# A change to a kernel

A Trainium2 kernel in raw Bass for eight cores. Each change is traced through the code before it is run; then its result is given, and at the end why.

## The kernel

This version passes the check below. Parts that the changes do not touch are left out, as marked.

~~~python
import math
import numpy as np
import ml_dtypes
import concourse.bass as bass
import concourse.mybir as mybir
from concourse.bass_utils import run_bass_kernel_spmd
F32 = mybir.dt.float32
BF16 = mybir.dt.bfloat16
I32 = mybir.dt.int32
AF = mybir.ActivationFunctionType
ALU = mybir.AluOpType
AX = mybir.AxisListType
S = 2048
DM = 2048
H = 16
NOPE = 128
RD = 64
VD = 128
QL = 768
KVL = 512
HID = 5632
NQ = 1024
# ... lines 23 to 35 left out
UNITS = 24
NU = H * UNITS
KRING = 3
LOOK = 2
LAG = 3
PRING = 6
ORDER = ((0, 0), (0, 1), (0, 2), (0, 3), (0, 4), (1, 0), (0, 5), (1, 1), (0, 6), (1, 2), (0, 7), (1, 3),
         (1, 8), (1, 9), (1, 10), (1, 11), (1, 4), (1, 12), (1, 5), (1, 13), (1, 6), (1, 14), (1, 7), (1, 15))
FIRST = (0, 5)
# ... lines 45 to 50 stand in the diff
C_MID = float(np.float32(2 * np.pi - C_HI))
C_LO = float(np.float64(2 * np.pi) - np.float64(C_HI) - np.float64(np.float32(C_MID)))
INV2PI = float(1.0 / (2 * np.pi))
LOG1E4_32 = float(np.log(10000.0) / 32.0)
class Count:
    def __init__(self, nc, name, table):
        self.guard = nc.semaphore(name)
        self.h = self.guard.__enter__()
        self.name, self.table, self.n = name, table, 0
    def up(self, *key, by=1):
        self.n += by
        self.table[(self.name,) + key] = self.n
        return self.h, by
    def dma(self, *key):
        return self.up(*key, by=16)
    def also(self, *key):
        self.table[(self.name,) + key] = self.n
    def at(self, *key):
        return self.h, self.table.get((self.name,) + key, 1)
    def now(self):
        return self.h, self.n
class Alloc:
# ... lines 73 to 83 left out
    def sb(self, name, shape, dt, side=None):
        return self.put(name, self.nc.sbuf_tensor("%s__%d" % (name, self.k), shape, dt, side=side))
    def ps(self, name, shape, dt=F32):
        return self.put(name, self.nc.psum_tensor("%s__%d" % (name, self.k), shape, dt))
    def free(self, *names):
        for name in sorted(names, key=lambda n: -self.order[n]):
            self.guards.pop(name).__exit__(None, None, None)
            self.order.pop(name)
class Mem:
    pass
def dram(nc):
# ... lines 95 to 97 left out
    d.x_own = inp("x_own", [NQ, DM])
    d.x_oth = inp("x_oth", [NQ, DM])
    d.pos = inp("pos", [128, NT])
    d.second = inp("second", [128, 1])
    d.w_kvr = inp("w_kvr", [128, 16, KVL + RD])
    d.w_cq = inp("w_cq", [128, 16, QL])
    d.g_q_b = inp("g_q_b", [128, QL])
    d.g_kv_b = inp("g_kv_b", [128, KVL])
# ... lines 106 to 108 left out
    d.w_uv = inp("w_uv", [128, 4, H * VD])
    d.w_o = inp("w_o", [H * VD, DM])
# ... lines 111 to 116 left out
    d.y_out = nc.dram_tensor("y", [NQ, DM], F32, kind="ExternalOutput").ap()
    d.x1_scr = nc.dram_tensor("x1_scr", [NQ, DM], F32, kind="Internal").ap()
    return d
def memory(nc):
    al, m = Alloc(nc), Mem()
    m.al = al
    sb, ps = al.sb, al.ps
    def at(name, shape, dt, kb):
        return nc.alloc_sbuf_tensor_at(name, shape, dt, offset=BASE + int(kb * 1024))
    m.iden = sb("iden", [128, 128], BF16)
    m.pick = sb("pick", [128, 255], BF16)
    m.mask = sb("mask", [128, 128], BF16)
    m.ones16 = sb("ones16", [64, 16], BF16)
    m.rec = [sb("rec%d" % i, [128, 2, 2], F32) for i in range(2)]
    m.epsln = sb("epsln", [128, 1], F32)
    m.epsrms = sb("epsrms", [128, 1], F32)
    m.sgate_c = sb("sgate_c", [128, NH], F32)
    m.sup_c = sb("sup_c", [128, NH], F32)
    m.pos = sb("pos", [128, NT], F32)
    m.second = sb("second", [128, 1], F32)
    m.invf = sb("invf", [128, 32], F32)
    m.invfr = sb("invfr", [128, 32], F32)
# ... lines 139 to 149 stand in the diff
    m.gq = at("gq", [128, QL], F32, 159)
    m.idif = at("idif", [128, 128], F32, 46)
    m.mdif = at("mdif", [128, 64], F32, 46.5)
    m.v = at("v", [128, H, 16, VD + 1], BF16, -0.5)
    m.wo_sb = at("wo_sb", [128, 16, DM], BF16, 0)
    m.kvT = at("kvT", [128, 4, S], BF16, 64)
    m.kpe = at("kpe", [65, S], BF16, 80)
    m.cqT = at("cqT", [128, 6, NQ], BF16, 84)
# ... lines 158 to 161 left out
    m.wuv = at("wuv", [128, 4, H * VD], BF16, 124)
    m.h = [at("h%d" % i, [128, DM], BF16, 164 + 4 * i) for i in range(2)]
    m.hT = [at("hT%d" % i, [128, 16, 128], BF16, 172 + 4 * i) for i in range(2)]
    m.gkv = at("gkv", [128, KVL], F32, 198)
    m.wkvr = at("wkvr", [128, 16, KVL + RD], BF16, 180)
    m.qa = at("qa", [128, 32, 32], F32, 152)
    m.qb = at("qb", [128, 32, 32], F32, 156)
    m.qr = [at("qr%d" % i, [128, H, 2, 32], BF16, 160 + 2 * i) for i in range(2)]
    m.qrs = [at("qrs%d" % i, [128, H, RD], BF16, 164 + 2 * i) for i in range(2)]
    m.qsq = [at("qsq%d" % i, [128, 512], BF16, 96 + 2 * i) for i in range(2)]
    m.q = at("q", [128, H, NQ], BF16, 136)
    m.qpe = at("qpe", [65, H, NQ], BF16, 168)
# ... lines 174 to 186 stand in the diff
    m.stg = [at("stg%d" % i, [128, 1024], I32, 168 + 4 * i) for i in range(STG)]
    m.b12 = at("b12", [128, 1024], BF16, 184)
    m.b21 = at("b21", [128, 1024], BF16, 186)
    m.wc = [at("wc%d" % i, [128, 1024], BF16, 188 + 2 * i if i < 2 else 156 + 2 * i if i < 6 else 180 + 2 * i if i < 10 else 64)
            for i in range(SLOTS)]
    m.c5 = [at("c5%d" % i, [128, 512], F32, 66 + 2 * i) for i in range(2)]
    m.c2 = at("c2", [128, 512], F32, 70)
    m.c1 = at("c1", [128, 512], F32, 72)
    m.c3 = at("c3", [128, 512], F32, 74)
    m.gate = at("gate", [128, 2, NQ], BF16, 76)
    m.act = [at("act%d" % i, [128, NQ], BF16, 2 * i if i < 32 else 136 + 2 * (i - 32)) for i in range(NH)]
# ... lines 198 to 201 left out
    m.ps_h = ps("ps_h", [128, 16, 128], BF16)
    m.ps_kv = ps("ps_kv", [128, 512])
    m.ps_v = [ps("ps_v%d" % i, [128, 512]) for i in range(2)]
    m.ps_cq = ps("ps_cq", [128, 1024])
    m.ps_t = ps("ps_t", [128, 8, 128], BF16)
    al.free("ps_t", "ps_cq", "ps_v1", "ps_v0", "ps_kv", "ps_h")
    m.ps_nq = ps("ps_nq", [128, 1024])
    m.ps_q = [ps("ps_q%d" % i, [128, 512]) for i in range(2)]
    m.ps_qp = ps("ps_qp", [128, 32, 32])
    m.ps_qt = ps("ps_qt", [64, 16, 128], BF16)
    al.free("ps_qt", "ps_qp")
# ... lines 213 to 228 stand in the diff
        self.every = []
        def c(name):
            self.every.append(Count(nc, name, table))
            return self.every[-1]
        self.pe, self.dve, self.act, self.pool = c("pe_done"), c("dve_done"), c("act_done"), c("pool_done")
        self.pos_in, self.gkv_in, self.small = c("pos_in"), c("gkv_in"), c("small_in")
        self.x_in = [c("x_in%d" % i) for i in range(6)]
# ... lines 236 to 257 left out
def head_of(u):
    return u // UNITS
def slot_of(u):
    return ORDER[u % UNITS][0]
def block_of(u):
    return ORDER[u % UNITS][1]
def first_of(u):
    return u % UNITS in FIRST
def last_of(u):
    return u % UNITS in LAST
def pass_of(u):
    return 2 * head_of(u) + slot_of(u)
def last_unit(p):
    return p // 2 * UNITS + LAST[p % 2]
# ... lines 272 to 277 left out
def key_step(i):
    return KEY_STEPS.index(i % UNITS) if head_of(i) < H - LOOK and i % UNITS in KEY_STEPS else None
def norm_step(i):
    return NORM_STEPS.index(i % UNITS) if head_of(i) < H - LOOK and i % UNITS in NORM_STEPS else None
def turn_step(i):
    if i % UNITS == TURN_STEPS[0]:
        return 2 * head_of(i)
    if i >= UNITS and i % UNITS == TURN_STEPS[1] - UNITS:
# ... lines 286 to 294 stand in the diff
    return {PEN: ("pe sums", n), KEYS: ("k", h, n), NORMS: ("k sums", h)}[kind]
def sync_program(e, d, m, s):
    def rows(n):
        src = d.x_oth if n < 8 else d.x_own
        e.dma_start(out=m.x[x_slot(n)][:, :], in_=src[(n % 8) * 128:(n % 8 + 1) * 128, :]).then_inc(*s.x_in[x_slot(n)].dma(n))
    rows(0)
    e.dma_start(out=m.pos[:, :], in_=d.pos).then_inc(*s.pos_in.dma("positions"))
    rows(1)
    e.dma_start(out=m.gkv[:, :], in_=d.g_kv_b).then_inc(*s.gkv_in.dma("g kv"))
    for n in range(2, NT):
        if 4 <= n < 8:
            e.wait_ge(*s.act.at("h", n - 4))
        elif n >= 10:
# ... lines 308 to 313 left out
    for h in range(H):
        e.wait_ge(*s.dve.at("bound", h))
        e.dma_start(out=m.qpe[64:65, h, :], in_=m.bnd[h:h + 1, :]).then_inc(*s.bound_in.dma(h))
    sync_second(e, d, m, s)
def gpsimd_program(e, d, m, s):
# ... lines 319 to 339 left out
    for t in range(8):
        b = t % 2
        e.wait_ge(*s.dve.at("q products", t))
        if t >= 2:
            e.wait_ge(*s.pe.at("q turned", t - 2))
            e.wait_ge(*s.act.at("q pe squares", t - 2))
        e.tensor_tensor(m.qr[b][:, :, 0, :], qa[:, :, 0, :], qb[:, :, 1, :], ALU.subtract).then_inc(*pool.up("q lower", t))
        e.tensor_tensor(m.qr[b][:, :, 1, :], qa[:, :, 1, :], qb[:, :, 0, :], ALU.add).then_inc(*pool.up("q rotated", t))
    def key_weights(g):
        e.dma_start(out=m.wuk[g % 2][:, :, :], in_=d.w_uk[g, :, :, :]).then_inc(*s.wuk_in[g % 2].dma(g))
    e.wait_ge(*s.pe.at("q pe", 7))
    key_weights(0)
    e.wait_ge(*s.act.at("h", 7))
# ... lines 353 to 362 stand in the diff
        h, a0 = head_of(i), start_of(i)
        if is_masked(i):
            z0 = a0 // 128 * 128
            e.wait_ge(*s.act.at("exp", i))
            e.tensor_tensor(m.p[:, i % PRING, z0:a0 + 64], m.p[:, i % PRING, z0:a0 + 64], m.mask[:, 64 + z0 - a0:128],
                            ALU.mult).then_inc(*pool.up("masked", i))
        if i % UNITS == 4:
# ... lines 370 to 377 left out
    out_rows(H - 2)
    out_rows(H - 1)
    gpsimd_second(e, d, m, s)
def tensor_program(t, d, m, s):
    pe = s.pe
    def turn(n):
# ... lines 384 to 389 left out
        for c in range(16):
            i = t.transpose(m.ps_h[:, c, :], m.h[n % 2][:, c * 128:(c + 1) * 128], m.iden[:, :])
            if c in (7, 15):
                i.then_inc(*pe.up("turned", n, c // 8))
    def project_kv(n):
# ... lines 395 to 398 left out
        for c in range(16):
            if n == 0 and c % 4 == 0:
                t.wait_ge(*s.wkvr_in[c // 4].at("kvr"))
            i = t.matmul(kv_bank(m, n)[:, :], m.hT[n % 2][:, c, :], m.wkvr[:, c, 0:KVL], start=(c == 0), stop=(c == 15))
        i.then_inc(*pe.up("kv", n))
    def project_rest(n):
# ... lines 405 to 415 left out
        for c in range(16):
            i = t.matmul(m.ps_cq[:, QL:QL + RD], hT[:, c, :], m.wkvr[:, c, KVL:KVL + RD], start=(c == 0), stop=(c == 15))
        i.then_inc(*pe.up("projected", n))
    def turn_kv(n):
# ... lines 420 to 423 left out
        elif n:
            t.wait_ge(*s.act.at("kvT", n - 1))
        for c in range(4):
            t.transpose(m.ps_t[:, c, :], m.kvn[n % 2][:, c * 128:(c + 1) * 128], m.iden[:, :])
        t.transpose(m.ps_t[0:64, 4, :], m.kvn[n % 2][:, KVL:KVL + RD], m.iden[:, :]).then_inc(*pe.up("kv turned", n))
    def turn_cq(n):
        t.wait_ge(*s.dve.at("cq", n))
        t.wait_ge(*s.dve.at("kvT", n))
        for c in range(6):
            i = t.transpose(m.ps_t[:, c, :], m.cqn[n % 2][:, c * 128:(c + 1) * 128], m.iden[:, :])
# ... lines 434 to 485 left out
    def turn_queries(n):
# ... lines 487 to 490 left out
        for h in range(H):
            i = t.transpose(m.ps_qt[:, h, :], rows[:, h, :], m.iden[:, :])
        i.then_inc(*pe.up("q turned", n))
    def query_half(h, n):
# ... lines 495 to 497 left out
            if h < 8:
                if h:
                    t.wait_ge(*(s.act if n else s.dve).at("q", j - 2))
                elif n:
                    t.wait_ge(*s.dve.at("v", 62))
            elif h < 10:
                if h == 8:
                    t.wait_ge(*(s.act if n else s.dve).at("q", j - 2))
                else:
                    t.wait_ge(*s.dve.at("q products", 7))
            else:
                t.wait_ge(*(s.act if n else s.dve).at("q", j - 4))
            for c in range(6):
                i = t.matmul(m.ps_q[n if h < 8 else j % 4][:, :], m.wq[1 + h // 8][:, c, (h % 8) * 128:(h % 8 + 1) * 128],
# ... lines 512 to 521 stand in the diff
            t.wait_ge(*s.wuk_in[g % 2].at(g))
        for c in range(4):
            i = t.matmul(out, m.wuk[g % 2][:, c, (h % 4) * 128:(h % 4 + 1) * 128], m.kvT[:, c, n * 512:(n + 1) * 512],
                         start=(c == 0), stop=(c == 3))
        i.then_inc(*pe.up("k", h, n))
    def key_norms(h, n, out, squares):
        t.wait_ge(*s.dve.at("k squares", h, n))
        r = 127 - 32 * n - h
        t.matmul(out, m.pick[:, r:r + 128], squares, start=(n == 0), stop=(n == 3)).then_inc(*pe.up("k norms", h, n))
    def first_task(j):
        kind, h, n = TASKS[j]
        out = m.ps_k[j % 2][:, :]
        if j >= 2:
            t.wait_ge(*s.dve.at(*task_event(j - 2)))
        else:
# ... lines 537 to 543 stand in the diff
            for k in range(4):
                key_norms(h, k, out, m.first_sq[k][:, :])
    for n in range(8):
        rotated_part(n)
        query_half(n, 0)
        query_half(n, 1)
        if n:
            query_norms(n - 1)
            turn_queries(n - 1)
    turn_queries(7)
    for h in range(8, H):
        j = 2 * (h - TASK_HEAD)
        query_half(h, 0)
# ... lines 557 to 568 stand in the diff
            h, sl, kc, a0 = head_of(i), slot_of(i), block_of(i), start_of(i)
            if i % UNITS == 0:
                t.wait_ge(*s.bound_in.at(h))
            if i >= 3:
                t.wait_ge(*s.act.at("exp", i - 3))
            t.matmul(m.ps_s[i % 3][:, a0:512], m.kno[h % KRING][:, kc * 128:(kc + 1) * 128],
                     m.q[:, h, sl * 512 + a0:(sl + 1) * 512], start=True, stop=False)
            t.matmul(m.ps_s[i % 3][:, a0:512], m.kpe[:, kc * 128:(kc + 1) * 128],
# ... lines 577 to 580 left out
        hk = head_of(i) + LOOK
        n = key_step(i)
        if n is not None:
            if n or hk > LOOK:
                t.wait_ge(*(s.dve.at("k", hk, n - 1) if n else s.dve.at("k sums", hk - 1)))
            project_keys(hk, n, m.ps_f[:, :])
        n = norm_step(i)
        if n is not None:
            if n == 0:
                t.wait_ge(*s.dve.at("k", hk, 3))
            key_norms(hk, n, m.ps_f[:, :], m.ksq[n][:, :])
        if i < LAG:
            continue
        u = i - LAG
        h, kc, a0, b = head_of(u), block_of(u), start_of(u), slot_of(u)
        t.wait_ge(*ready(s, u))
        if u == 0:
            t.wait_ge(*s.pool.at("column of ones"))
        if first_of(u):
# ... lines 600 to 605 stand in the diff
                            m.v[:, h, kc, :], start=first_of(u) and j % 2 == 0, stop=last_of(u) and j == 3,
                            skip_group_check=True)
        i_mm.then_inc(*pe.up("values", u))
    tensor_second(t, d, m, s)
def turn_context(t, m, s, p):
    t.wait_ge(*s.dve.at("ctx rows", p))
    for j in range(4):
        c = 256 * (j // 2 * 4 + 3) + j % 2 * 128
        i = t.transpose(m.ps_cx[p % 2][:, :, :].rearrange("p b c -> p (b c)").bitcast(BF16)[:, c:c + 128],
                        m.cxn[p % 2][:, j * 128:(j + 1) * 128], m.iden[:, :])
    i.then_inc(*s.pe.up("ctx turned", p))
def vector_program(v, d, m, s):
# ... lines 618 to 620 left out
    v.memset(m.ones16[:, :], 1.0).then_inc(*dve.up("ones"))
    v.memset(m.mask[:, 0:64], 0.0).then_inc(*dve.up("mask zeros"))
    v.memset(m.pick[:, :], 0.0).then_inc(*dve.up("zeros"))
    v.memset(m.epsln[:, :], LN_EPS).then_inc(*dve.up("eps"))
    v.memset(m.epsrms[:, :], RMS_EPS).then_inc(*dve.up("eps"))
    v.memset(m.kpe[64:65, :], 1.0).then_inc(*dve.up("ones row"))
# ... lines 627 to 629 left out
    v.tensor_scalar(m.iden[:, :], m.idif[:, :], 0.0, None, ALU.is_equal).then_inc(*dve.up("identity"))
    v.wait_ge(*s.act.at("freq"))
    v.wait_ge(*s.pos_in.at("positions"))
    for n in range(NT):
        v.tensor_scalar(m.ta[:, n, :], m.invf[:, :], m.pos[:, n:n + 1], None, ALU.mult).then_inc(*dve.up("angle"))
    after()
    v.tensor_scalar(m.tk[:, :, :], m.ta[:, :, :], INV2PI, None, ALU.mult).then_inc(*dve.up("turns"))
# ... lines 637 to 640 left out
    for part in (C_HI, C_MID, C_LO):
        after()
        v.tensor_scalar(m.t1[:, :, :], m.tk[:, :, :], part, None, ALU.mult).then_inc(*dve.up("part"))
# ... lines 644 to 647 left out
    def stats(n):
        st = m.st[n % 3]
# ... lines 650 to 652 left out
        for j in range(4):
            v.bn_stats(st[:, 6 * j:6 * j + 6], m.x[x_slot(n)][:, j * 512:(j + 1) * 512]).then_inc(*dve.up("stats", n, j))
        after()
        v.bn_aggr(st[:, 24:26], st[:, 0:24]).then_inc(*dve.up("var", n))
        v.wait_ge(*s.act.at("dev", n))
        v.reciprocal(st[:, 27:28], st[:, 26:27]).then_inc(*dve.up("rdev", n))
        after()
        v.tensor_scalar(st[:, 28:29], st[:, 24:25], st[:, 27:28], -1.0, ALU.mult, ALU.mult).then_inc(*dve.up("shift", n))
# ... lines 661 to 665 left out
    def kv_rows(n):
# ... lines 667 to 672 left out
        v.scalar_tensor_tensor(m.kvn[n % 2][:, 0:KVL], kv_bank(m, n)[:, :], rs[:, 4:5], m.gkv[:, :],
                               ALU.mult, ALU.mult).then_inc(*dve.up("kv", n))
    def rotate_key(n):
        v.wait_ge(*(s.act.at("cq dev", n) if n >= 8 else s.pe.at("projected", n)))
        kr = m.ps_cq[:, QL:QL + RD].rearrange("p (two f) -> p two f", two=2)
        v.tensor_tensor(m.ra[:, 0:2, :], kr, m.cos[:, n, :].unsqueeze(1).to_broadcast([128, 2, 32]), ALU.mult).then_inc(*dve.up("k cos", n))
        v.tensor_tensor(m.ra[:, 2:4, :], kr, m.sin[:, n, :].unsqueeze(1).to_broadcast([128, 2, 32]), ALU.mult).then_inc(*dve.up("k sin", n))
        after()
        v.tensor_sub(m.kvn[n % 2][:, KVL:KVL + 32], m.ra[:, 0, :], m.ra[:, 3, :]).then_inc(*dve.up("k lower", n))
        v.tensor_add(m.kvn[n % 2][:, KVL + 32:KVL + 64], m.ra[:, 1, :], m.ra[:, 2, :]).then_inc(*dve.up("k rotated", n))
    def cq_rows(n):
# ... lines 684 to 688 left out
        v.scalar_tensor_tensor(m.cqn[n % 2][:, :], m.ps_cq[:, 0:QL], rs[:, 5:6], m.gq[:, :],
                               ALU.mult, ALU.mult).then_inc(*dve.up("cq", n))
# ... lines 691 to 704 left out
    v.tensor_scalar(m.tk[:, :, :], m.tk[:, :, :], 2.0, None, ALU.mult).then_inc(*dve.up("sine 2"))
    v.tensor_scalar(m.t2[:, :, :], m.t1[:, :, :], -2.0, 1.0, ALU.mult, ALU.add).then_inc(*dve.up("cosine 2"))
# ... lines 707 to 711 left out
    v.tensor_scalar(m.sin[:, :, :], m.t1[:, :, :], 2.0, None, ALU.mult).then_inc(*dve.up("sin"))
    v.tensor_scalar(m.cos[:, :, :], m.t2[:, :, :], -2.0, 1.0, ALU.mult, ALU.add).then_inc(*dve.up("cos"))
    for n in range(8):
# ... lines 715 to 720 left out
        if n == 7:
            v.wait_ge(*s.small.at("constants"))
            v.tensor_scalar(m.mask[64:128, 64:128], m.mdif[64:128, :], 0.0, m.second[64:128, 0:1], ALU.mult, ALU.add).then_inc(*dve.up("mask"))
# ... lines 724 to 750 left out
    def query_sums(n):
        v.wait_ge(*s.act.at("q pe squares", n))
        v.reduce_sum(m.qsf[:, n % 2, :], m.qrs[n % 2][:, :, :], AX.X).then_inc(*dve.up("q pe sums of", n))
        after()
        v.tensor_copy(m.qs[:, n, :], m.qsf[:, n % 2, :]).then_inc(*dve.up("q pe sums", n))
# ... lines 756 to 758 left out
    for n in range(8):
# ... lines 760 to 762 left out
        v.tensor_tensor(m.qa[:, :, :], m.ps_qp[:, :, :], m.cos[:, 8 + n, :].unsqueeze(1).to_broadcast([128, 32, 32]),
                        ALU.mult).then_inc(*dve.up("q cos", n))
        v.tensor_tensor(m.qb[:, :, :], m.ps_qp[:, :, :], m.sin[:, 8 + n, :].unsqueeze(1).to_broadcast([128, 32, 32]),
                        ALU.mult).then_inc(*dve.up("q products", n))
# ... lines 767 to 769 left out
    query_sums(7)
    def key_rows(h, n, ps):
        v.wait_ge(*s.pe.at("k", h, n))
        v.tensor_copy(m.kno[h % KRING][:, n * 512:(n + 1) * 512], ps).then_inc(*dve.up("k", h, n))
    def key_squares(h, n, out):
        after()
        v.tensor_tensor(out, m.kno[h % KRING][:, n * 512:(n + 1) * 512], m.kno[h % KRING][:, n * 512:(n + 1) * 512],
# ... lines 777 to 783 stand in the diff
        for n in range(1, 4):
            v.tensor_copy(m.kmx[0:16, n:n + 1], m.kmx[32 * n:32 * n + 16, 0:1]).then_inc(*dve.up("k max", h, n))
    def bound(h):
        k2, z, r, w = [m.kmx[0:16, 16 + i:17 + i] for i in range(4)]
        after()
        v.reduce_max(k2, m.kmx[0:16, 0:4], AX.X).then_inc(*dve.up("k max of", h))
        after()
        v.tensor_scalar(z.bitcast(I32), k2.bitcast(I32), 0.5, ROOT_BITS, ALU.mult, ALU.add).then_inc(*dve.up("root guess", h))
        after()
        v.reciprocal(r, z).then_inc(*dve.up("over guess", h))
        after()
        v.scalar_tensor_tensor(w, k2, r, z, ALU.mult, ALU.add).then_inc(*dve.up("root", h))
# ... lines 796 to 804 stand in the diff
        if kind == PEN:
            v.wait_ge(*s.pe.at("pe sums", n))
            v.tensor_copy(m.pen[32 * n:32 * n + 16, :], ps[0:16, :]).then_inc(*dve.up("pe sums", n))
        elif kind == KEYS:
            key_rows(h, n, ps[:, :])
# ... lines 810 to 815 stand in the diff
        if h == 8:
            v.wait_ge(*s.pe.at("q", 15))
            v.memset(m.pen[:, :], 0.0).then_inc(*dve.up("pe zeros"))
            after()
# ... lines 820 to 827 stand in the diff
        v.reciprocal(m.rec[p % 2][:, :, :], cx[:, :, :, VD]).then_inc(*dve.up("one over sum", p))
        after()
        if p >= 2:
            v.wait_ge(*s.pe.at("ctx turned", p - 2))
        v.tensor_tensor(m.cxn[p % 2][:, :].rearrange("p (b t c) -> p b t c", b=2, t=2), cx[:, :, :, 0:VD],
                        m.rec[p % 2][:, :, :].unsqueeze(3).to_broadcast([128, 2, 2, VD]), ALU.mult).then_inc(*dve.up("ctx rows", p))
    def context_columns(p):
        h, sl = p // 2, p % 2
        v.wait_ge(*s.pe.at("ctx turned", p))
        v.tensor_copy(m.q[:, h, sl * 512:(sl + 1) * 512].rearrange("p (b c) -> p b c", b=2),
                      m.ps_cx[sl][:, :, :].rearrange("p b c -> p (b c)").bitcast(BF16).rearrange("p (b c) -> p b c", b=2)[:, :, 768:1024]
                      ).then_inc(*dve.up("ctx", p))
    for i in range(NU + LAG):
        hk = head_of(i) + LOOK
# ... lines 842 to 844 left out
        n = key_step(i)
        if n is not None:
            key_rows(hk, n, m.ps_f[:, :])
        if i >= LAG and last_of(i - LAG):
            normalise(pass_of(i - LAG))
        if n is not None:
            key_squares(hk, n, m.ksq[n][:, :])
# ... lines 852 to 858 stand in the diff
    off, c0 = (64, n * 256) if n < 8 else (0, (n - 8) * 256)
    e.wait_ge(*s.pe.at("kv turned", n))
    copy(m.kvT[:, :, c0:c0 + 256].rearrange("p c (b k) -> p c b k", b=2)[:, :, :, off:off + 64],
         m.ps_t[:, 0:4, :].rearrange("p c (b k) -> p c b k", b=2)).then_inc(*count.up("kvT rows", n))
    copy(m.kpe[0:64, c0:c0 + 256].rearrange("p (b k) -> p b k", b=2)[:, :, off:off + 64],
         m.ps_t[0:64, 4, :].rearrange("p (b k) -> p b k", b=2)).then_inc(*count.up("kvT", n))
def scalar_program(a, d, m, s):
# ... lines 866 to 869 left out
    a.activation(m.invf[:, :], m.invfr[:, :], AF.Exp, scale=-LOG1E4_32).then_inc(*act.up("freq"))
    a.wait_ge(*s.dve.at("reduced"))
    a.activation(m.tk[:, :, :], m.ta[:, :, :], AF.Sin, scale=0.25).then_inc(*act.up("sine"))
    def deviation(n):
        st = m.st[n % 3]
        a.wait_ge(*s.dve.at("var", n))
        a.activation(st[:, 26:27], st[:, 25:26], AF.Sqrt, bias=m.epsln[:, 0:1]).then_inc(*act.up("dev", n))
    def normalise(n):
        st = m.st[n % 3]
# ... lines 879 to 881 left out
        a.activation(m.h[n % 2][:, :], m.x[x_slot(n)][:, :], AF.Identity, bias=st[:, 28:29], scale=st[:, 27:28]).then_inc(*act.up("h", n))
# ... lines 883 to 889 left out
    def kv_root(n):
# ... lines 891 to 894 left out
        a.activation(m.kvn[n % 2][:, 0:KVL], kv_bank(m, n)[:, :], AF.Square, accum_out=rs[:, 0:1]).then_inc(*act.up("kv squares", n))
        after()
        a.activation(rs[:, 2:3], rs[:, 0:1], AF.Sqrt, scale=1.0 / KVL, bias=m.epsrms[:, 0:1]).then_inc(*act.up("kv dev", n))
    def cq_root(n):
# ... lines 899 to 902 left out
        a.activation(m.cqn[n % 2][:, :], m.ps_cq[:, 0:QL], AF.Square, accum_out=rs[:, 1:2]).then_inc(*act.up("cq squares", n))
        after()
        a.activation(rs[:, 3:4], rs[:, 1:2], AF.Sqrt, scale=1.0 / QL, bias=m.epsrms[:, 0:1]).then_inc(*act.up("cq dev", n))
# ... lines 906 to 915 left out
    a.activation(m.t2[:, :, :], m.t1[:, :, :], AF.Sqrt, bias=1.0, scale=-1.0).then_inc(*act.up("trig"))
# ... lines 917 to 943 left out
    def rotated_squares(n):
        a.wait_ge(*s.pool.at("q rotated", n))
        if n >= 2:
            a.wait_ge(*s.dve.at("q pe sums", n - 2))
        a.activation(m.qrs[n % 2][:, :, :], m.qr[n % 2][:, :, :, :].rearrange("p h two f -> p h (two f)"),
                     AF.Square).then_inc(*act.up("q pe squares", n))
# ... lines 950 to 952 left out
    def query_rows(h):
        a.wait_ge(*s.pe.at("q", 2 * h + 1))
        a.activation(m.q[:, h, 512:1024], m.ps_q[1 if h < 8 else (2 * h + 1) % 4][:, :], AF.Copy).then_inc(*act.up("q", 2 * h + 1))
        for n in (1, 0):
# ... lines 957 to 960 left out
            if h:
                a.wait_ge(*s.pe.at("q norms", h - 1, n))
            a.activation(m.qsq[n][:, :], m.q[:, h, n * 512:(n + 1) * 512], AF.Square).then_inc(*act.up("q squares", h, n))
    for n in range(8):
        if n:
            rotated_squares(n - 1)
        query_rows(n)
        if n:
            rotated_columns(n - 1)
    rotated_squares(7)
# ... lines 971 to 990 stand in the diff
B22, B12, B11, B21 = range(4)
M5, M3, M1, M2, M4, M6, M7 = range(7)
NM = NH
OUT = {"c12": (0, 1), "c21": (1, 0), "c22": (1, 1), "c11": (0, 0)}
BANKS_Y = (4, 5, 6, 7, 2, 3, 0, 1)
def piece_cast(s, n):
# ... lines 997 to 999 left out
def product_bank(m, i, r):
    return m.ps_m[(5 * i + {M6: M3, M7: M1}.get(r, r)) % 8]
def sync_second(e, d, m, s):
# ... lines 1003 to 1014 left out
    for tt in range(8):
        b = tt % 2
        if tt >= 2:
            e.wait_ge(*s.act.at("ln2 h", tt - 2))
            e.wait_ge(*s.x1_out[b].at(tt - 2))
        else:
            e.wait_ge(*s.pe.at("k", H - 1, 3))
        e.dma_start(out=m.x1t[b][:, :], in_=d.x_own[tt * 128:(tt + 1) * 128, :]).then_inc(*s.xr_in[b].dma("ln2", tt))
# ... lines 1023 to 1026 left out
def gpsimd_second(e, d, m, s):
    for tt in range(8):
        e.wait_ge(*s.dve.at("x1", tt, 3))
        e.dma_start(out=d.x1_scr[tt * 128:(tt + 1) * 128, :], in_=m.x1t[tt % 2][:, :]).then_inc(*s.x1_out[tt % 2].dma(tt))
# ... lines 1031 to 1034 left out
    for ds in range(4):
        for tt in range(8):
            i = ds * 8 + tt
# ... lines 1038 to 1042 left out
            e.dma_start(out=m.x1r[b][:, :],
                        in_=d.x1_scr[tt * 128:(tt + 1) * 128, ds * 512:(ds + 1) * 512]).then_inc(*s.x1_in[b].dma(i))
    for i in range(28, 32):
        b = i % 4
        e.wait_ge(*s.dve.at("y", i))
        e.dma_start(out=d.y_out[(i % 8) * 128:(i % 8 + 1) * 128, 1536:2048], in_=m.y1[b][:, :]).then_inc(*s.y_out[b].dma(i))
    for i in range(28, 32):
        e.wait_ge(*s.y_out[i % 4].at(i))
def o_bank(tt, ds):
    return (tt * 4 + ds) % 6
# ... lines 1053 to 1063 stand in the diff
    def out_part(n, c):
        tt, ds = n // 4, n % 4
        return t.matmul(m.ps_o[n % 6][:, :], m.q[:, c, tt * 128:(tt + 1) * 128],
                        m.wo_sb[:, c, ds * 512:(ds + 1) * 512], start=(c == 0), stop=(c == 15))
    for n in range(6):
        if n == 4:
            t.wait_ge(*s.dve.at("ctx", 2 * H - 2))
# ... lines 1071 to 1076 left out
    turn_context(t, m, s, 2 * H - 1)
# ... lines 1078 to 1080 left out
                t.wait_ge(*s.dve.at("ctx", 2 * c))
                t.wait_ge(*s.wo_in[c].at("o"))
            i = out_part(n, c)
        i.then_inc(*pe.up("o", n // 4, n % 4))
    t.wait_ge(*s.dve.at("ctx", 2 * H - 1))
    for n in range(6, 32):
        t.wait_ge(*s.dve.at("x1", (n - 6) // 4, (n - 6) % 4))
# ... lines 1088 to 1094 stand in the diff
            t.wait_ge(*s.act.at("cast", 4 * i + (B22 if r == M5 else B11)))
        else:
            t.wait_ge(*s.dve.at("mix", i, r))
        n = 5 * i + r - 8
        if r == M6:
            t.wait_ge(*s.dve.at("c12", i))
        elif r == M7:
            t.wait_ge(*s.dve.at("c22 part", i))
        elif n >= 0:
            if n % 5 == M5:
                t.wait_ge(*s.act.at("c5", n // 5))
            elif n % 5 == M3:
                t.wait_ge(*s.dve.at("c22", n // 5))
            elif n % 5 == M1:
                t.wait_ge(*s.dve.at("c11", n // 5))
            elif n % 5 == M2:
# ... lines 1111 to 1125 left out
    t.wait_ge(*s.dve.at("left read", 7))
    product(0, M2)
    t.wait_ge(*s.act.at("right", 7))
# ... lines 1129 to 1140 left out
    for ds in range(4):
        g0 = PIECES + ds * 22
        def part(s0, s1, tt):
            for sec in range(s0, s1):
                for j in range(2):
                    hc = sec * 2 + j
                    i = t.matmul(m.ps_y[BANKS_Y[tt]][:, :], m.act[hc][:, tt * 128:(tt + 1) * 128],
# ... lines 1148 to 1151 left out
        for tt in range(8):
            if ds:
                t.wait_ge(*s.dve.at("y", (ds - 1) * 8 + tt))
            elif tt == 0:
                t.wait_ge(*s.dve.at("c11", NM - 2))
            elif tt == 3:
                t.wait_ge(*s.act.at("c5", NM - 1))
            elif tt == 4:
                t.wait_ge(*s.act.at("c2", NM - 1))
            elif tt == 5:
                t.wait_ge(*s.dve.at("c21", NM - 1))
            elif tt == 6:
                t.wait_ge(*s.dve.at("c22", NM - 1))
            elif tt == 7:
# ... lines 1166 to 1170 left out
        for sec in range(4, 18):
            t.wait_ge(*s.dve.at("cast", g0 + sec))
            for j in range(2):
                hc = sec * 2 + j
                for tt in range(8):
                    i = t.matmul(m.ps_y[BANKS_Y[tt]][:, :], m.act[hc][:, tt * 128:(tt + 1) * 128],
# ... lines 1177 to 1180 left out
        if ds == 0:
            t.wait_ge(*s.dve.at("act", NM - 1, "c11"))
        for tt in range(8):
            part(18, 22, tt).then_inc(*pe.up("y", ds * 8 + tt))
        for sec in range(18, 22):
            pe.also("used", g0 + sec)
def vector_second(v, d, m, s):
# ... lines 1188 to 1198 left out
    def left_first(tt):
        half, cols = tt // 4, slice(tt % 4 * 128, (tt % 4 + 1) * 128)
        turned, x11 = m.ps_t2[:, 0:8, :], m.xc[M3][:, :, cols]
        v.wait_ge(*s.pe.at("h2 turned", tt, 0))
        if half == 0:
            v.tensor_copy(x11, turned).then_inc(*dve.up("left read", tt))
        else:
            v.tensor_sub(m.xc[M6][:, :, cols], turned, x11).then_inc(*dve.up("left less", tt))
    def left_rest(tt):
        half, cols = tt // 4, slice(tt % 4 * 128, (tt % 4 + 1) * 128)
        turned = m.ps_t2[:, 0:8, :]
        x11, x22, less = m.xc[M3][:, :, cols], m.xc[M4][:, :, cols], m.xc[M7][:, :, cols]
        v.wait_ge(*s.act.at("right", tt))
        if half == 0:
            v.wait_ge(*dve.at("left read", tt))
            v.tensor_add(m.xc[M5][:, :, cols], x11, less).then_inc(*dve.up("tok sum", tt))
            return
        v.tensor_add(m.xc[M1][:, :, cols], x11, x22).then_inc(*dve.up("cross sum", tt))
        v.tensor_add(m.xc[M2][:, :, cols], turned, x22).then_inc(*dve.up("left read", tt))
        v.tensor_sub(less, less, x22).then_inc(*dve.up("cross less", tt))
    def blend(i, r):
# ... lines 1220 to 1229 left out
        elif r >= 2:
            v.wait_ge(*s.pe.at("o", 7, 3))
            if r >= 6 or i:
                v.wait_ge(*s.pe.at("h2 turned", 7, 1))
        v.tensor_tensor(slot(m, i, r)[:, :], x[:, :], y[:, :], op).then_inc(*dve.up("mix", i, r))
    def gated(i, which, c):
# ... lines 1236 to 1241 left out
        v.scalar_tensor_tensor(m.act[hc][:, a * 512:(a + 1) * 512], c[:, :], m.sup_c[:, hc:hc + 1],
                               m.gate[:, b, a * 512:(a + 1) * 512], ALU.mult, ALU.mult).then_inc(*dve.up("act", i, which))
    for tt in range(8):
        b = tt % 2
        st = m.st2[b]
        for ds in range(4):
            v.wait_ge(*s.pe.at("o", tt, ds))
            if ds == 0:
                v.wait_ge(*s.xr_in[b].at("ln2", tt))
            xp = m.x1t[b][:, ds * 512:(ds + 1) * 512]
# ... lines 1252 to 1267 stand in the diff
    blend(0, M1)
    left_rest(7)
    blend(0, M4)
    blend(0, M6)
    blend(0, M7)
    for i in range(NM):
        c5 = m.c5[i % 2]
# ... lines 1275 to 1313 left out
    for ds in range(4):
        for sec in range(22):
            n = PIECES + ds * 22 + sec + AHEAD
            if n < PIECES + 88:
                cast(n)
        for tt in range(8):
            i = ds * 8 + tt
# ... lines 1321 to 1324 left out
            v.tensor_mul(m.y1[b][:, :], m.ps_y[BANKS_Y[tt]][:, :], m.sdbc[:, ds * 512:(ds + 1) * 512]).then_inc(*dve.up("scaled", i))
# ... lines 1326 to 1328 left out
def scalar_second(a, d, m, s):
    act = s.act
    def right(tt):
        a.wait_ge(*s.pe.at("h2 turned", tt, 1))
        out = m.xc[M7] if tt < 4 else m.xc[M4]
        a.activation(out[:, :, tt % 4 * 128:(tt % 4 + 1) * 128], m.ps_t2[:, 8:16, :], AF.Copy).then_inc(*act.up("right", tt))
    def cast(i, j):
# ... lines 1336 to 1343 left out
        elif j == B21:
# ... lines 1345 to 1347 left out
        else:
# ... lines 1349 to 1355 left out
            elif i:
                a.wait_ge(*s.pe.at("h2 turned", 7, 1))
            elif r == M2:
                a.wait_ge(*s.pe.at("o", 7, 3))
        a.activation(out[:, :], m.stg[n % STG][:, :], AF.Copy, bias=-128.0).then_inc(*act.up("cast", n))
    def silu(i, which, c):
        if i % 2:
            return
        ta, b = OUT[which]
        a.wait_ge(*s.dve.at(which, i))
        if i:
            a.wait_ge(*s.dve.at("act", i - 1, which))
        a.activation(m.gate[:, b, ta * 512:(ta + 1) * 512], c[:, :], AF.Silu,
                     scale=m.sgate_c[:, i + b:i + b + 1]).then_inc(*act.up("silu", i, which))
# ... lines 1370 to 1384 stand in the diff
    right(7)
    cast(0, B21)
    for i in range(NM):
        c5 = m.c5[i % 2]
        a.wait_ge(*s.pe.at("m", i, M5))
        if i >= 2 and i % 2:
            a.wait_ge(*s.dve.at("act", i - 2, "c11"))
        elif i >= 2:
# ... lines 1393 to 1405 left out
        elif i:
# ... lines 1407 to 1411 left out
def lay_out(table):
    nc = bass.Bass("TRN2", target_bir_lowering=False)
    d, m, s = dram(nc), memory(nc), Signals(nc, table)
# ... lines 1415 to 1422 left out
def build_nc():
    table = {}
    lay_out(table)
    return lay_out(table)
# ... lines 1427 to 1433 left out
def kernel(**inputs):
# ... lines 1435 to 1438 left out
    w_uq = f("L0_attn_w_uq").reshape(QL, H, NOPE + RD)
    w_kr = f("L0_attn_w_kr")
    w = {
        "w_kvr": rows_of(np.concatenate([f("L0_attn_w_dkv"), w_kr], axis=1), 16),
        "w_cq": rows_of(f("L0_attn_w_dq"), 16),
        "w_uq_pe": rows_of(np.ascontiguousarray(w_uq[:, :, NOPE:]).reshape(QL, H * RD), 6),
# ... lines 1445 to 1462 left out
    strips = np.arange(S).reshape(16, 2, 64)
    for core in range(8):
# ... lines 1465 to 1474 left out
    y = np.empty((4, S, DM), dtype=np.float32)
    for core in range(8):
# ... lines 1477 to 1479 left out
~~~

## The check

Each version is built for the chip and then run in the instruction-level simulator with its race detector on. The run must end, and the outputs must be finite and agree with the reference within bounds. A version can fail by a data race, a semaphore race, a deadlock, NaN or inf, wrong values, a read of memory that it has not written, or a refusal by the build. The simulator fills memory that was never written with NaN and refuses most reads of bytes that still belong to an earlier tile. The race detector takes semaphore waits and drains, with what follows from them, as order. Queue order serves between TensorE's matmuls and transposes, except in the row-tile case below; on another engine it does not order a compute instruction's write after an earlier compute instruction's read, whatever the distance. It also counts as data races, when nothing orders them, two engines on one PSUM bank and 32-partition quadrant, reads included; two matmuls from different row tiles of one tiling mode into one bank and quadrant; and two Pool instructions in which different Q7 cores both read or both write the same 16 partitions, the cores being counted from each operand's start partition. A wait on an engine's compute instruction covers its earlier compute instructions. Most reads of SBUF or PSUM bytes last written under another tensor's name are refused, padding included.

## Change 1, to the kernel above

~~~diff
--- before.py
+++ after.py
@@ -45,6 +45,7 @@
 LAST = (10, 23)
 KEY_STEPS = (2, 7, 12, 17)
 NORM_STEPS = (20, 21, 22, 23)
+BOUND_STEP = 8
 TURN_STEPS = (16, 30)
 ROOT_BITS = float(0x1FBD1DF5)
 C_HI = 6.28125
@@ -139,11 +140,12 @@
     m.st = [sb("st%d" % i, [128, 32], F32) for i in range(3)]
     m.st2 = [sb("st2%d" % i, [128, 32], F32) for i in range(2)]
     m.rs = [sb("rs%d" % i, [128, 8], F32) for i in range(2)]
+    m.warm = sb("warm", [128, 1], F32)
     m.qs = sb("qs", [128, 8, 16], BF16)
     m.qsf = sb("qsf", [128, 2, 16], F32)
     m.kmx = sb("kmx", [128, 32], F32)
     m.ra = sb("ra", [128, 4, 32], F32)
-    m.kvn = [sb("kvn%d" % i, [128, KVL + RD], BF16) for i in range(2)]
+    m.kvn = [at("kvn%d" % i, [128, KVL + RD], BF16, -2.75 + 1.125 * i) for i in range(2)]
     m.x = [at("x%d" % i, [128, DM], F32, 8 * i if i < 4 else 140 + 8 * (i - 4)) for i in range(6)]
     m.ta, m.tk, m.t1, m.t2 = [at("trig%d" % i, [128, NT, 32], F32, 32 + 2 * i) for i in range(4)]
     m.cqn = [at("cqn%d" % i, [128, QL], BF16, 156 + 1.5 * i) for i in range(2)]
@@ -174,13 +176,14 @@
     m.kno = [at("kno%d" % i, [128, S], BF16, 108 + 4 * i if i < 2 else 88) for i in range(KRING)]
     m.pen = at("pen", [128, 512], F32, 116)
     m.sums = at("sums", [128, 512], F32, 118)
-    m.bnd = at("bnd", [16, NQ], BF16, 120)
+    m.bnd = at("bnd", [16, NQ], BF16, -2.5)
+    m.kpe_sq = at("kpe_sq", [64, S], BF16, 164)
     m.first_sq = [at("first_sq%d" % i, [128, 512], BF16, 104 + i) for i in range(4)]
     m.wuk = [at("wuk%d" % i, [128, 4, 512], BF16, 100 + 4 * i) for i in range(2)]
     m.ksq = [at("ksq%d" % i, [128, 512], BF16, 84 + i) for i in range(4)]
     m.p = at("p", [128, PRING, 512], BF16, 92)
-    m.cxn = [at("cxn%d" % i, [128, 512], BF16, 98 + i) for i in range(2)]
-    m.qn = at("qn", [16, NQ], F32, 132)
+    m.cxn = [at("cxn%d" % i, [128, 512], BF16, 124 + i) for i in range(2)]
+    m.qn = [at("qn%d" % i, [16, NQ], F32, 120 + 12 * i) for i in range(2)]
     m.x1t = [at("x1t%d" % i, [128, DM], F32, 64 + 8 * i) for i in range(2)]
     m.h2 = [at("h2%d" % i, [128, DM], BF16, 192 + 4 * i) for i in range(2)]
     m.xc = [at("xc%d" % i, [128, 8, 512], BF16, 80 + 8 * i) for i in range(7)]
@@ -213,16 +216,21 @@
     m.ps_q += [ps("ps_q%d" % i, [128, 512]) for i in (2, 3)]
     m.ps_k = [ps("ps_k%d" % i, [128, 512]) for i in range(2)]
     al.free("ps_k1", "ps_k0", "ps_q3", "ps_q2", "ps_q1", "ps_q0", "ps_nq")
+    m.ps_cx = [None, ps("ps_cx1", [128, 2, 512])]
     m.ps_s = [ps("ps_s%d" % i, [128, 512]) for i in range(3)]
     m.ps_f = ps("ps_f", [128, 512])
-    m.ps_cx = [ps("ps_cx%d" % i, [128, 2, 512]) for i in range(2)]
-    al.free("ps_cx1", "ps_cx0", "ps_f", "ps_s2", "ps_s1", "ps_s0")
+    m.ps_cx[0] = ps("ps_cx0", [128, 2, 512])
+    al.free("ps_cx0", "ps_f", "ps_s2", "ps_s1", "ps_s0", "ps_cx1")
+    m.ps_t2 = ps("ps_t2", [128, 16, 128], BF16)
     m.ps_o = [ps("ps_o%d" % i, [128, 512]) for i in range(6)]
-    m.ps_t2 = ps("ps_t2", [128, 16, 128], BF16)
     al.free("ps_t2", *["ps_o%d" % i for i in range(6)])
-    m.ps_m = [ps("ps_m%d" % i, [128, 512]) for i in range(8)]
+    m.ps_m = [None] * 8
+    for i in (6, 7, 0, 1, 2, 3, 4, 5):
+        m.ps_m[i] = ps("ps_m%d" % i, [128, 512])
     al.free(*["ps_m%d" % i for i in range(8)])
-    m.ps_y = [ps("ps_y%d" % i, [128, 512]) for i in range(8)]
+    m.ps_y = [None] * 8
+    for i in (6, 7, 0, 1, 2, 3, 4, 5):
+        m.ps_y[i] = ps("ps_y%d" % i, [128, 512])
     return m
 class Signals:
     def __init__(self, nc, table):
@@ -286,9 +294,12 @@
         return 2 * head_of(i) - 1
     return None
 PEN, KEYS, NORMS = range(3)
-TASKS = [(PEN, 0, n) for n in range(4)]
+TASKS = []
 for _h in range(LOOK):
-    TASKS += [(KEYS, _h, _n) for _n in range(4)] + [(NORMS, _h, 3)]
+    TASKS += [(KEYS, _h, _n) for _n in range(4)]
+    if _h == 0:
+        TASKS += [(PEN, _h, _n) for _n in range(4)]
+    TASKS += [(NORMS, _h, 3)]
 TASK_HEAD = H - len(TASKS) // 2
 def task_event(j):
     kind, h, n = TASKS[j]
@@ -353,10 +364,11 @@
     e.wait_ge(*s.dve.at("mask"))
     e.memset(m.v[:, :, :, VD:VD + 1], 1.0).then_inc(*pool.up("column of ones"))
     e.wait_ge(*s.pe.at("q", 2 * H - 1))
-    e.wait_ge(*s.pe.at("q norms", H - 1, 1))
-    e.memset(m.p[:, :, :], 0.0).then_inc(*pool.up("p zeros"))
+    e.memset(m.p[:, 1, 0:64], 0.0).then_inc(*pool.up("p zeros", 1))
+    e.memset(m.p[:, 3, 128:192], 0.0).then_inc(*pool.up("p zeros", 3))
     e.wait_ge(*s.pe.at("k norms", LOOK - 1, 3))
     key_weights(1)
+    e.wait_ge(*pool.at("p zeros", 3))
     def out_rows(c):
         e.dma_start(out=m.wo_sb[:, c, :], in_=d.w_o[c * 128:(c + 1) * 128, :]).then_inc(*s.wo_in[c].dma("o"))
     for i in range(NU):
@@ -512,10 +524,16 @@
                              m.cqT[:, c, n * 512:(n + 1) * 512], start=(c == 0), stop=(c == 5))
             i.then_inc(*pe.up("q", j))
     def query_norms(h):
+        if h == 8:
+            t.wait_ge(*s.act.at("q length", 0))
         for n in range(2):
             t.wait_ge(*s.act.at("q squares", h, n))
             t.matmul(m.ps_nq[:, n * 512:(n + 1) * 512], m.pick[:, 127 - h:255 - h], m.qsq[n][:, :],
-                     start=(h == 0), stop=(h == H - 1)).then_inc(*pe.up("q norms", h, n))
+                     start=(h % 8 == 0), stop=(h % 8 == 7)).then_inc(*pe.up("q norms", h, n))
+    def rotated_norms(g):
+        t.wait_ge(*s.dve.at("q pe sums", 7))
+        for n in range(8):
+            t.matmul(m.ps_nq[0:16, n * 128:(n + 1) * 128], m.qs[:, n, :], m.iden[:, :], start=False, stop=False)
     def project_keys(h, n, out):
         g = h // 4
         if h % 4 == 0 and n == 0:
@@ -537,7 +555,7 @@
             t.wait_ge(*s.act.at("q pe", 7))
         if kind == PEN:
             t.wait_ge(*s.act.at("k pe squares", n))
-            t.matmul(out[0:16, :], m.ones16[:, :], m.first_sq[n][0:64, :], start=True, stop=True).then_inc(*pe.up("pe sums", n))
+            t.matmul(out[0:16, :], m.ones16[:, :], m.kpe_sq[:, n * 512:(n + 1) * 512], start=True, stop=True).then_inc(*pe.up("pe sums", n))
         elif kind == KEYS:
             project_keys(h, n, out)
         else:
@@ -557,12 +575,11 @@
         if h >= TASK_HEAD:
             first_task(j)
         query_half(h, 1)
+        if h in (8, 10):
+            rotated_norms(h // 10)
         query_norms(h - 1)
         if h >= TASK_HEAD:
             first_task(j + 1)
-    t.wait_ge(*s.dve.at("q pe sums", 7))
-    for n in range(8):
-        t.matmul(m.ps_nq[0:16, n * 128:(n + 1) * 128], m.qs[:, n, :], m.iden[:, :], start=False, stop=False)
     query_norms(H - 1)
     for i in range(NU + LAG):
         if i < NU:
@@ -600,6 +617,8 @@
             if pass_of(u) >= 2:
                 t.wait_ge(*s.dve.at("ctx", pass_of(u) - 2))
             elif b:
+                t.wait_ge(*s.act.at("q length", 1))
+            else:
                 t.wait_ge(*s.dve.at("k sums", LOOK - 1))
         for j in range(a0 // 128, 4):
             i_mm = t.matmul(m.ps_cx[b][:, j // 2, j % 2 * (VD + 1):(j % 2 + 1) * (VD + 1)], m.p[:, u % PRING, j * 128:(j + 1) * 128],
@@ -777,7 +796,9 @@
                         ALU.mult).then_inc(*dve.up("k squares", h, n))
     def key_sums(h, ps):
         v.wait_ge(*s.pe.at("k norms", h, 3))
+        v.wait_ge(*dve.at("pe sums", 3))
         v.tensor_tensor(m.sums[:, :], ps, m.pen[:, :], ALU.add).then_inc(*dve.up("k sums", h))
+    def key_max(h):
         after()
         v.reduce_max(m.kmx[:, 0:1], m.sums[:, :], AX.X).then_inc(*dve.up("k max", h, 0))
         after()
@@ -796,9 +817,9 @@
         after()
         if h:
             v.wait_ge(*s.bound_in.at(h - 1))
-        else:
-            v.wait_ge(*s.act.at("q length"))
-        v.tensor_scalar(m.bnd[:, :], m.qn[:, :], w, -0.51, ALU.mult, ALU.mult).then_inc(*dve.up("bound", h))
+        if h % 8 == 0:
+            v.wait_ge(*s.act.at("q length", h // 8))
+        v.tensor_scalar(m.bnd[:, :], m.qn[h // 8][:, :], w, -0.51, ALU.mult, ALU.mult).then_inc(*dve.up("bound", h))
     def first_task(j):
         kind, h, n = TASKS[j]
         ps = m.ps_k[j % 2]
@@ -810,6 +831,8 @@
             key_squares(h, n, m.first_sq[n][:, :])
         else:
             key_sums(h, ps[:, :])
+            key_max(h)
+            bound(h)
     for h in range(8, H):
         j = 2 * (h - TASK_HEAD)
         query_rows(h)
@@ -820,8 +843,6 @@
         if h >= TASK_HEAD:
             first_task(j)
             first_task(j + 1)
-    bound(0)
-    bound(1)
     def normalise(p):
         v.wait_ge(*s.pe.at("values", last_unit(p)))
         cx = m.ps_cx[p % 2][:, :, 0:2 * (VD + 1)].rearrange("p b (t c) -> p b t c", c=VD + 1)
@@ -852,7 +873,9 @@
         n = norm_step(i)
         if n == 3:
             key_sums(hk, m.ps_f[:, :])
-            bound(hk)
+        if i % UNITS == BOUND_STEP and LOOK < hk <= H:
+            key_max(hk - 1)
+            bound(hk - 1)
     context_columns(2 * H - 1)
     vector_second(v, d, m, s)
 def kv_columns(copy, e, m, s, count, n):
@@ -971,20 +994,24 @@
     rotated_columns(7)
     a.wait_ge(*s.dve.at("q pe sums", 7))
     def rotated_key_squares(n):
-        a.activation(m.first_sq[n][0:64, :], m.kpe[0:64, n * 512:(n + 1) * 512], AF.Square).then_inc(*act.up("k pe squares", n))
+        a.activation(m.kpe_sq[:, n * 512:(n + 1) * 512], m.kpe[0:64, n * 512:(n + 1) * 512], AF.Square).then_inc(*act.up("k pe squares", n))
     for h in range(8, H):
         if h < 12:
             rotated_key_squares(h - 8)
         query_rows(h)
+        if h == 8:
+            a.wait_ge(*s.pe.at("q norms", 7, 1))
+            a.activation(m.qn[0][:, :], m.ps_nq[0:16, :], AF.Sqrt).then_inc(*act.up("q length", 0))
     a.wait_ge(*s.pe.at("q norms", H - 1, 1))
-    a.activation(m.qn[:, :], m.ps_nq[0:16, :], AF.Sqrt).then_inc(*act.up("q length"))
+    a.activation(m.qn[1][:, :], m.ps_nq[0:16, :], AF.Sqrt).then_inc(*act.up("q length", 1))
+    a.activation(m.warm[:, :], m.epsln[:, :], AF.Exp).then_inc(*act.up("exponential table"))
     for i in range(NU):
         a0 = start_of(i)
         a.wait_ge(*s.pe.at("scores", i))
         if i >= PRING:
             a.wait_ge(*s.pe.at("values", i - PRING))
-        elif i == 0:
-            a.wait_ge(*s.pool.at("p zeros"))
+        elif i in (1, 3):
+            a.wait_ge(*s.pool.at("p zeros", i))
         a.activation(m.p[:, i % PRING, a0:512], m.ps_s[i % 3][:, a0:512], AF.Exp, scale=SCALE).then_inc(*act.up("exp", i))
     scalar_second(a, d, m, s)
 BLOCKS = ((1, 1), (0, 1), (0, 0), (1, 0))
@@ -1053,11 +1080,13 @@
 def tensor_second(t, d, m, s):
     pe = s.pe
     def turn(tt):
-        t.wait_ge(*s.act.at("ln2 h", tt))
+        t.wait_ge(*s.act.at("ln2 h left", tt))
         if tt:
             t.wait_ge(*s.dve.at("left read", tt - 1))
             t.wait_ge(*s.act.at("right", tt - 1))
         for c in range(16):
+            if c == 8:
+                t.wait_ge(*s.act.at("ln2 h", tt))
             i = t.transpose(m.ps_t2[:, c, :], m.h2[tt % 2][:, c * 128:(c + 1) * 128], m.iden[:, :])
             if c in (7, 15):
                 i.then_inc(*pe.up("h2 turned", tt, c // 8))
@@ -1088,7 +1117,7 @@
         for c in range(16):
             i = out_part(n, c)
         i.then_inc(*pe.up("o", n // 4, n % 4))
-        if n % 4 == 3 and n >= 7:
+        if n == 7 or n > 7 and n % 4 == 1:
             turn(n // 4 - 1)
     def product(i, r):
         if r in (M5, M2):
@@ -1252,16 +1281,19 @@
             v.tensor_add(xp, m.ps_o[o_bank(tt, ds)][:, :], xp).then_inc(*dve.up("x1", tt, ds))
             v.wait_ge(*dve.now())
             v.bn_stats(st[:, ds * 6:(ds + 1) * 6], xp).then_inc(*dve.up("x1 stats", tt, ds))
+            if tt >= 2 and ds == 2:
+                left_first(tt - 1)
+                left_rest(tt - 1)
         v.wait_ge(*dve.now())
         v.bn_aggr(st[:, 24:26], st[:, 0:24]).then_inc(*dve.up("ln2 var", tt))
-        if tt:
-            left_first(tt - 1)
+        if tt == 1:
+            left_first(0)
         v.wait_ge(*s.act.at("ln2 dev", tt))
         v.reciprocal(st[:, 27:28], st[:, 26:27]).then_inc(*dve.up("ln2 rdev", tt))
         v.wait_ge(*dve.now())
         v.tensor_scalar(st[:, 28:29], st[:, 24:25], st[:, 27:28], -1.0, ALU.mult, ALU.mult).then_inc(*dve.up("ln2 shift", tt))
-        if tt:
-            left_rest(tt - 1)
+        if tt == 1:
+            left_rest(0)
         if tt == 4:
             blend(0, M3)
     left_first(7)
@@ -1370,15 +1402,19 @@
     for tt in range(8):
         b = tt % 2
         st = m.st2[b]
+        if tt >= 2:
+            right(tt - 1)
         a.wait_ge(*s.dve.at("ln2 var", tt))
         a.activation(st[:, 26:27], st[:, 25:26], AF.Sqrt, bias=m.epsln[:, 0:1]).then_inc(*act.up("ln2 dev", tt))
         a.wait_ge(*s.dve.at("ln2 shift", tt))
         if tt >= 2:
             a.wait_ge(*s.pe.at("h2 turned", tt - 2, 1))
-        a.activation(m.h2[b][:, :], m.x1t[b][:, :], AF.Identity, bias=st[:, 28:29],
+        a.activation(m.h2[b][:, 0:1024], m.x1t[b][:, 0:1024], AF.Identity, bias=st[:, 28:29],
+                     scale=st[:, 27:28]).then_inc(*act.up("ln2 h left", tt))
+        a.activation(m.h2[b][:, 1024:2048], m.x1t[b][:, 1024:2048], AF.Identity, bias=st[:, 28:29],
                      scale=st[:, 27:28]).then_inc(*act.up("ln2 h", tt))
-        if tt:
-            right(tt - 1)
+        if tt == 1:
+            right(0)
         if tt in (2, 3):
             cast(0, tt - 2)
     cast(0, B11)
~~~

### Trace

1. Hunks in order.
- BOUND_STEP = 8 is added.
- `warm` is added; `kvn` moves to -2.75 KB.
- `bnd` goes to -2.5, `kpe_sq` is new at 164, `cxn` goes to 124, `qn` is split to 120 and 132.
- PSUM order changes for `ps_cx`, `ps_t2`, `ps_m` and `ps_y`.
- TASKS put four KEYS before PEN.
- Pool zeroes only two pieces of `p`.
- Query norms become two groups, each with `rotated_norms`.
- First context waits are swapped.
- `key_max` splits from `key_sums`; `bound` moves.
- Scalar gains `q length` 0 and 1, and the `warm` Exp.
- In the second part `turn`, `left_*` and `right` move, and `h2` is written in halves.

2. Low SBUF. `kvn` is 576 × 2 = 1152 B each: -2.75 to -1.625 and -1.625 to -0.5, ending where `v` starts. `bnd` is 2 KB, -2.5 to -0.5. The stacked tiles lose 2304 B and gain `warm`. BASE is not printed, so that sum cannot be formed. `bnd` over `kvn`: the first write, `bound(0)`, follows `v.wait_ge(*s.pe.at("k norms", h, 3))`, which covers every earlier `kv turned`. Ordered.

3. `kpe_sq`, 164 to 168. It covers `qrs` and heads 14 and 15 of `q` (136 + 2·14 = 164). Are the `qrs` reads done? Scalar passes `a.wait_ge(*s.dve.at("q pe sums", 7))` first. TASKS has 14 entries as before, so TASK_HEAD = 9: h=9 runs tasks 0,1; h=11 PEN 0,1; h=12 PEN 2,3; h=13 NORMS 0 and KEYS 1,0; h=15 KEYS 1,3 and NORMS 1. Head 14 of `q` is written only after PE's `q` 28 or 29, issued after task 7, and matmuls complete in order as the Trainium skill's TensorE page states. The squares for n=0..3 are made at h=8..11, before their readers at h=11,12.

4. `qn[0]` at 120 to 124 is written early, at h=8. Does a live weight sit there? The `wq` addresses are left out. `pen` at 116 is zeroed after `q` 15, and `qn[0]` is written after `q norms` 7,1, which PE issues after `q` 17. No printed tile is live there. `qn[1]` keeps the old place and time.

5. Norm groups. Heads 0 to 6 accumulate from start at head 0; at h=8 `rotated_norms(0)` adds, then `query_norms(7)` stops. Scalar reads after `q norms` 7,1. PE's next write there, `query_norms(8)` at h=9, waits `q length` 0. That start matmul opens group 1, and `rotated_norms(1)` comes at h=10, after it. Row h comes from `pick[:, 127-h:...]`; `qn[h // 8]` row h is therefore complete, and other rows are finite and not sent. No cycle: `query_rows(8)` needs `q` 17, Vector's copy of `q` 16 and earlier norms, and `q pe sums` 7 is made before the Vector loop at h=8.

6. Bounds. `bound(0)` at h=13 waits `q length` 0, made at h=8. `bound(1)` at h=15 waits `bound_in` 0, which Sync sends after `bound` 0. Later, head 1 step 8 has hk=3, giving `bound(2)`; head 14 has hk=16, giving `bound(15)`. Each precedes its head's first score. `sums` lives from step 23 to step 8, and the next write is at step 23; `after()` calls in `bound` separate the old read from it. `bound(8)` waits `q length` 1.

7. Early `bound_in` 0: does score 0 lose an order it had through Vector's finished loop? Before it PE runs `query_norms(15)`, waiting for both `q squares` 15, which read what `q` 30 and 31 wrote; the wait for Vector's half stands in lines 957 to 960, left out, though the squares need it. Then all `ps_q` banks are drained.

8. PSUM. The earlier phase: nq 0-1, q0..q3 2-5, k 6-7. Now cx1 0-1, s 2-4, f 5, cx0 6-7. Context slot 0 falls on `ps_k` and waits `k sums` 1; slot 1 falls on `ps_nq` and waits `q length` 1. Both match the swapped waits. Next t2 takes 0-1 (cx1) and o0..o5 take 2-7 (s, f, cx0), the same pairs as before. m6,m7 take t2's banks and m0..m5 take o's; y follows m. No pair changes.

9. `p` zeros. Score columns give a0 = 64·kc in slot 0 and 64·(kc-8) in slot 1's masked blocks; `start_of` is left out, but the memset pieces agree. Units with a0 odd in 64s: 1, 3, 6, 10, 13, 15, 19, 23. Unit 1 uses ring 1, [0:64], zeroed; unit 3 ring 3, [128:192], zeroed. Unit 6 uses ring 0, filled by unit 0. Unit 10 needs ring 4 [384:448], written from 256 by unit 4. Units 13 and 19 follow unit 7 in ring 1; 15 follows 9; 23 follows 5. All are finite and under `p`. Rings 1 and 3 lie in `cqT`, read until `q` 31, which Pool awaits. Ring 4 overlaps `qsq[0]`, but exp 4 follows PE's last norms. Pool's mask waits `p zeros` 3.

10. `cxn` at 124 to 126 sits over `wuv`; PE has finished with it before `values`. `xc[5]` at 120 to 128 is written at tt=5 by `left_first(4)`, long after `ctx turned` 31.

11. Second part. PE turns 0 at n=7, 1 at n=9, up to 6 at n=29. Vector at tt=2, ds=2 has seen o(2,2), n=10, so `turn(1)` was issued already. `turn(1)` needs `ln2 h` 1, `left read` 0 and `right` 0, all from tt=1. Scalar's `right(1)`, first at tt=2, needs only `h2 turned` 1,1; `left_rest(1)` then proceeds. At tt=7, `left_first(6)` needs turn(6) at n=29, before n=30; turn(6) needs `left read` 5, made at tt=6, ds=2. No cycle. Where `turn(7)` stands is left out.

12. `h2` halves: transposes c=0..7 read columns 0 to 1023 after `ln2 h left`; c=8 waits `ln2 h`. Both writes follow `h2 turned` tt-2,1. The x1 reload waits `ln2 h`, the later half.

13. `warm` reads `epsln`, set long before through Vector waits, and is never read. `pen` is complete before NORMS 0, with `v.wait_ge(*dve.at("pe sums", 3))`. `first_sq` is rewritten by KEYS 1 only after `k norms` 0,3.

14. No step leaves a fault. The riskiest new access is PE's early use of former `ps_nq` and `ps_k` banks for context, closed by `t.wait_ge(*s.act.at("q length", 1))` and the `k sums` wait. What remains is the unprinted BASE and `wq` addresses. The forecast is a pass.

Verdict before the run: it passes the check (chance of passing: 85 in 100).

### Result

The version passed the check.

## Why change 1 passed

A near version failed with a data race:

~~~text
RaceCondition: Single-core race (core 0)
READ(pen_91) without proper synchronization with prior op WRITE(pen_91) which is DVE instruction #397, but this READ is only synchronized with DVE instructions through #396.
Prior Instruction I-12474 : DVE TensorCopy out=[dt.float32@pen_91_set+49152:[[512, 16], [1, 512]]] in=[dt.float32@ps_k1__40_set:[[512, 16], [1, 512]]]  update:S[dve_done]++1
Current Instruction I-12478 : DVE TensorTensor out=[dt.float32@sums_92_set:[[512, 128], [1, 512]]] in=[dt.float32@ps_k0__39_set:[[512, 128], [1, 512]], dt.float32@pen_91_set:[[512, 128], [1, 512]]] op=AluOpType.add  update:S[dve_done]++1
~~~

From that version to this one:

~~~diff
--- before.py
+++ after.py
@@ -217,14 +217,19 @@
     m.ps_k = [ps("ps_k%d" % i, [128, 512]) for i in range(2)]
     al.free("ps_k1", "ps_k0", "ps_q3", "ps_q2", "ps_q1", "ps_q0", "ps_nq")
+    m.ps_cx = [None, ps("ps_cx1", [128, 2, 512])]
     m.ps_s = [ps("ps_s%d" % i, [128, 512]) for i in range(3)]
     m.ps_f = ps("ps_f", [128, 512])
-    m.ps_cx = [ps("ps_cx%d" % i, [128, 2, 512]) for i in range(2)]
-    al.free("ps_cx1", "ps_cx0", "ps_f", "ps_s2", "ps_s1", "ps_s0")
+    m.ps_cx[0] = ps("ps_cx0", [128, 2, 512])
+    al.free("ps_cx0", "ps_f", "ps_s2", "ps_s1", "ps_s0", "ps_cx1")
+    m.ps_t2 = ps("ps_t2", [128, 16, 128], BF16)
     m.ps_o = [ps("ps_o%d" % i, [128, 512]) for i in range(6)]
-    m.ps_t2 = ps("ps_t2", [128, 16, 128], BF16)
     al.free("ps_t2", *["ps_o%d" % i for i in range(6)])
-    m.ps_m = [ps("ps_m%d" % i, [128, 512]) for i in range(8)]
+    m.ps_m = [None] * 8
+    for i in (6, 7, 0, 1, 2, 3, 4, 5):
+        m.ps_m[i] = ps("ps_m%d" % i, [128, 512])
     al.free(*["ps_m%d" % i for i in range(8)])
-    m.ps_y = [ps("ps_y%d" % i, [128, 512]) for i in range(8)]
+    m.ps_y = [None] * 8
+    for i in (6, 7, 0, 1, 2, 3, 4, 5):
+        m.ps_y[i] = ps("ps_y%d" % i, [128, 512])
     return m
 class Signals:
@@ -613,4 +618,6 @@
                 t.wait_ge(*s.dve.at("ctx", pass_of(u) - 2))
             elif b:
+                t.wait_ge(*s.act.at("q length", 1))
+            else:
                 t.wait_ge(*s.dve.at("k sums", LOOK - 1))
         for j in range(a0 // 128, 4):
@@ -790,4 +797,5 @@
     def key_sums(h, ps):
         v.wait_ge(*s.pe.at("k norms", h, 3))
+        v.wait_ge(*dve.at("pe sums", 3))
         v.tensor_tensor(m.sums[:, :], ps, m.pen[:, :], ALU.add).then_inc(*dve.up("k sums", h))
     def key_max(h):
~~~

The easiest place to break was `pen`. The new `TASKS` order is four KEYS, four PEN, then NORMS for head 0, so task 7 copies the last strip of `pen` and task 8 reads all of it in `key_sums`. Formerly PEN came first, so the four copies stood before the `k squares` of head 0 on Vector; PE's `key_norms` waits for those, and that order came back to Vector through `k norms`.

The near version lacks `v.wait_ge(*dve.at("pe sums", 3))`. In its message #397 is the copy from `ps_k1` into `pen` at offset 49152 = 96 × 512, the strip of n = 3. The TensorTensor reading `ps_k0` is task 8. "only synchronized with DVE instructions through #396" fits PE's `t.wait_ge(*s.dve.at(*task_event(j - 2)))`: at j = 8 that is task 6, `pe sums` 2, passed back through `k norms`. The added wait covers #397.

The deciding rule, from the message and the Trainium skill's VectorE page, is that Vector order alone does not make a read after a write safe on one engine.

The other two differing hunks move `ps_cx1` onto the `ps_nq` banks and add the wait on `q length` 1. Likely they guard the second Sqrt's read against early scores, since `bound(0)` now needs only `q length` 0. No run shows that (not run).

On a chip. No chip run of this version is shown, and a pass in the simulator leaves that open.

The trace in hindsight. The forecast was right. Step 13 decided it, by quoting the `pe sums` 3 wait, though in one line and without working out why PE's wait reaches only `pe sums` 2. Step 8 closed the context waits, which step 14 ranked above `pen`; the near run failed at `pen`. Steps 1 and 8 call the first context waits swapped, which is loose: the `k sums` wait moved from slot 1 to slot 0, which had none there before, and slot 1 gained a new wait on `q length` 1. Recounted and holding: TASK_HEAD 9, tasks 8 and 9 at h=13, `kvn` at 1152 B, the odd-start units, and turns at n = 7, 9 up to 29. Step 2 rested on the unprinted BASE, step 4 on the `wq` addresses, step 7 on lines 957 to 960, step 9 on `start_of`. The pass settles those doubts for the simulator only.

To carry over. When a task list is reordered, find for each buffer the last write before its first read on the same Vector queue, and check that a semaphore wait covers that very write; a wait passed back through PE two tasks late stops one write short.
